# A change to a kernel

A Trainium2 kernel in Tile for eight cores. Each change is traced through the code before it is run; then its result is given, and at the end why.

## The inputs

From the reference program:

~~~python
kernel_name = 'mk_seq_preln_d1_jaxref_r8_923712'
_drawn_inputs = setup_float32
def setup_float32(seed: int=0):
    np.random.seed(seed)
    _w = jnp.asarray
    def _L0_attn_setup():
        import jax, jax.numpy as jnp
        import numpy as np
        D_MODEL = 128
        D_STATE = 16
        D_CONV = 4
        EXPAND = 2
        D_INNER = EXPAND * D_MODEL
        DT_RANK = (D_MODEL + 15) // 16
        BATCH = 2
        SEQLEN = 256
        key = jax.random.key(0)
        ks = jax.random.split(key, 8)
        s = lambda k, shape, scale: jax.random.normal(k, shape, dtype=jnp.float32) * scale
        return {'x': s(ks[0], (BATCH, SEQLEN, D_MODEL), 1.0), 'W_in': s(ks[1], (D_MODEL, 2 * D_INNER), D_MODEL ** (-0.5)), 'conv_w': s(ks[2], (D_INNER, 1, D_CONV), 0.3), 'conv_b': jnp.zeros((D_INNER,), dtype=jnp.float32), 'W_x': s(ks[3], (D_INNER, DT_RANK + 2 * D_STATE), D_INNER ** (-0.5)), 'W_dt': s(ks[4], (DT_RANK, D_INNER), 2.0 * DT_RANK ** (-0.5)), 'b_dt': s(ks[5], (D_INNER,), 0.1), 'A_log': jnp.log(jnp.tile(jnp.arange(1, D_STATE + 1, dtype=jnp.float32), (D_INNER, 1))), 'D': jnp.ones((D_INNER,), dtype=jnp.float32), 'W_out': s(ks[6], (D_INNER, D_MODEL), D_INNER ** (-0.5))}
    _L0_attn_in = _L0_attn_setup()
    def _L0_ffn_setup():
        import jax, jax.numpy as jnp
        import numpy as np
        B, T, C = (4, 256, 128)
        E, FF, TOPK = (8, 256, 2)
        key = jax.random.key(0)
        k1, k2, k3, k4 = jax.random.split(key, 4)
        s_in = 1.0 / np.sqrt(C)
        s_ff = 1.0 / np.sqrt(FF)
        return {'x': jax.random.normal(k1, (B, T, C), dtype=jnp.float32), 'gate_w': jax.random.normal(k2, (E, C), dtype=jnp.float32) * s_in, 'w1': jax.random.normal(k3, (E, FF, C), dtype=jnp.float32) * s_in, 'w2': jax.random.normal(k4, (E, C, FF), dtype=jnp.float32) * s_ff}
    _L0_ffn_in = _L0_ffn_setup()
    _d = {'L0_attn_x': _L0_attn_in['x'], 'L0_attn_W_in': _L0_attn_in['W_in'], 'L0_attn_conv_w': _L0_attn_in['conv_w'], 'L0_attn_conv_b': _L0_attn_in['conv_b'], 'L0_attn_W_x': _L0_attn_in['W_x'], 'L0_attn_W_dt': _L0_attn_in['W_dt'], 'L0_attn_b_dt': _L0_attn_in['b_dt'], 'L0_attn_A_log': _L0_attn_in['A_log'], 'L0_attn_D': _L0_attn_in['D'], 'L0_attn_W_out': _L0_attn_in['W_out'], 'L0_ffn_gate_w': _L0_ffn_in['gate_w'], 'L0_ffn_w1': _L0_ffn_in['w1'], 'L0_ffn_w2': _L0_ffn_in['w2']}
    _x0 = _d['L0_attn_x']
    _d['L0_attn_x'] = jax.random.normal(jax.random.fold_in(jax.random.key(0), 1), (32, 256, 128), dtype=_x0.dtype)
    del _x0
    return _d
def setup_float32(seed=0):
    import zlib
    import numpy as np
    out = dict(_drawn_inputs(seed))
    spreads = {'L0_attn_conv_b': (0.0, 0.1), 'L0_attn_D': (1.0, 0.2)}
    factors = {'L0_attn_b_dt': 3.332}
    for name, (base, spread) in spreads.items():
        noise = np.random.default_rng([zlib.crc32(name.encode()), seed]).standard_normal(out[name].shape)
        drawn = base * np.exp(spread * noise) if base else spread * noise
        out[name] = jnp.asarray(drawn.astype(out[name].dtype))
    for name, factor in factors.items():
        out[name] = (out[name] * factor).astype(out[name].dtype)
    return out
def setup_inputs():
    return {k: jnp.asarray(v).astype(jnp.bfloat16) for k, v in setup_float32(0).items()}
~~~

## The kernel

This version passes the check below.

~~~python
import concourse.bass as bass
import concourse.tile as tile
from concourse import mybir
from contextlib import ExitStack
F32 = mybir.dt.float32
BF = mybir.dt.bfloat16
AF = mybir.ActivationFunctionType
ALU = mybir.AluOpType
ET = mybir.EngineType
PSUM = bass.MemoryType.PSUM
NE = 8
NS = 16
UNITS = [(0, 1), (1, 1), (2, 1), (3, 1)]
def tok(ap, j):
    base = (j // 2) * 256
    return ap[:, base + j % 2:base + 256:2]
def input_shard_spec():
    return {"L0_attn_x": (("core_a", "core_b", "hbm"), None, None)}
def kernel(tc, ins, outs):
    nc = tc.nc
    out = outs[0]
    x_d = ins["L0_attn_x"]
    groups = [list(range(8))]
    nu = len(UNITS)
    with ExitStack() as es:
        cp = es.enter_context(tc.sbuf_pool(name="const", bufs=1))
        hp = es.enter_context(tc.sbuf_pool(name="head", bufs=2))
        wp = es.enter_context(tc.sbuf_pool(name="work", bufs=2))
        dp = es.enter_context(tc.tile_pool(name="dscr", bufs=1, space=bass.MemoryType.DRAM))
        pb = es.enter_context(tc.tile_pool(name="pb", bufs=3, space=PSUM))
        py = es.enter_context(tc.tile_pool(name="py", bufs=2, space=PSUM))
        pm = es.enter_context(tc.tile_pool(name="pm", bufs=3, space=PSUM))
        x_sb = {}
        for u, (s0, ns) in enumerate(UNITS):
            x_sb[u] = cp.tile([128, 2 * ns, 128], BF, name=f"x{u}")
        def load_x(u, eng):
            s0, ns = UNITS[u]
            eng.dma_start(out=x_sb[u][:].rearrange("p (s j) c -> p s (j c)", j=2),
                          in_=x_d[s0:s0 + ns, :, :].rearrange("s (p j) c -> p s (j c)", j=2))
        load_x(0, nc.sync)
        cw1 = cp.tile([1, 1024], BF, name="cw1")
        nc.scalar.dma_start(out=cw1[:], in_=ins["L0_attn_conv_w"][:, :, :].rearrange("d o k -> o (d k)"))
        w_in = cp.tile([128, 512], BF, name="w_in")
        nc.sync.dma_start(out=w_in[:], in_=ins["L0_attn_W_in"][:, :])
        a_log = cp.tile([128, 2, NS], BF, name="a_log")
        nc.scalar.dma_start(out=a_log[:], in_=ins["L0_attn_A_log"][:, :].rearrange("(j p) n -> p j n", p=128))
        smb = cp.tile([6, 128], BF, name="smb")
        w_x = cp.tile([128, 2, 40], BF, name="w_x")
        w_dt = cp.tile([8, 256], BF, name="w_dt")
        load_x(1, nc.sync)
        for i, k in enumerate(["L0_attn_conv_b", "L0_attn_b_dt", "L0_attn_D"]):
            nc.gpsimd.dma_start(out=smb[2 * i:2 * i + 2, :], in_=ins[k][:].rearrange("(j p) -> j p", p=128))
        nc.sync.dma_start(out=w_x[:], in_=ins["L0_attn_W_x"][:, :].rearrange("(j p) n -> p j n", p=128))
        nc.sync.dma_start(out=w_dt[:], in_=ins["L0_attn_W_dt"][:, :])
        load_x(2, nc.sync)
        load_x(3, nc.sync)
        w_out = cp.tile([128, 2, 128], BF, name="w_out")
        gw = cp.tile([8, 128], BF, name="gw")
        w1 = cp.tile([128, NE, 2, 128], BF, name="w1")
        w2 = cp.tile([128, NE, 256], BF, name="w2")
        ones = cp.tile([128, 128], BF, name="ones")
        nc.vector.memset(ones[:], 1.0)
        ident = cp.tile([128, 128], BF, name="ident")
        nc.gpsimd.affine_select(out=ident[:], in_=ones[:], pattern=[[1, 128]], compare_op=ALU.is_equal,
                                fill=0.0, base=0, channel_multiplier=-1)
        mhalf = cp.tile([128, 4], F32, name="mhalf")
        nc.vector.memset(mhalf[:], -0.5)
        eps = cp.tile([128, 1], F32, name="eps")
        nc.vector.memset(eps[:], 1e-5)
        sm = cp.tile([128, 3, 2], F32, name="sm")
        negA = cp.tile([128, 2, NS], F32, name="negA")
        expA = cp.tile([128, 2, NS], F32, name="expA")
        wk = [cp.tile([128, 4, 128], BF, name=f"wk{i}") for i in range(2)]
        dD = cp.tile([128, 2, 128], BF, name="dD")
        wxT = cp.tile([8, 256], BF, name="wxT")
        wxd = cp.tile([128, 2, 256], BF, name="wxd")
        gT = cp.tile([128, 8], BF, name="gT")
        w1T = cp.tile([128, NE, 256], BF, name="w1T")
        w2T = cp.tile([128, NE, 2, 128], BF, name="w2T")
        def warm(n, w=128):
            ps = pm.tile([128, 128], F32, name="ps_w", tag="mm")
            for i in range(n):
                nc.tensor.matmul(ps[:, 0:w], lhsT=ones[:], rhs=ones[:, 0:w], start=True, stop=True)
        S = {}
        for u, (s0, ns) in enumerate(UNITS):
            S[u] = dict(ntt=2 * ns, T=256 * ns, ns=ns, s0=s0, G=2 // ns)
        clk = {"A": 0.0, "V": 0.0, "P": 0.0, "T": 0.0}
        def E(e, dur, dep=0.0):
            clk[e] = max(clk[e], dep) + dur
            return clk[e] + 0.1
        def vec(n, fast=False):
            return 0.068 + n * (0.00052 if fast else 0.00104)
        def act(n, ptr=False):
            return (0.145 if ptr else 0.055) + n * 0.00083
        def pe(n):
            return n * 0.0005
        def act_free(cost):
            if eptr[0] >= NSTEP or gcur[0] < 0:
                return clk["A"] + cost < clk["V"] + (0.6 if gcur[0] < NSTEP else 0.0)
            return eptr[0] - gcur[0] >= 7 and clk["A"] < clk["V"] + 1.0
        def copy(out_, in_, n, dep, force=None):
            if (act_free(act(n) - vec(n)) if force is None else force == "A"):
                nc.scalar.copy(out_, in_)
                return E("A", act(n), dep)
            nc.vector.tensor_copy(out_, in_)
            return E("V", vec(n), dep)
        def ln_stats(u, src, tag, on_act, dep):
            ntt = S[u]["ntt"]
            st = wp.tile([128, ntt, 6], F32, name="st", tag="st" + tag)
            mv = wp.tile([128, ntt, 2], F32, name="mv", tag="mv" + tag)
            for j in range(ntt):
                nc.vector.bn_stats(out=st[:, j, :], in_=src[:, j, :])
            for j in range(ntt):
                nc.vector.bn_aggr(out=mv[:, j, :], in_=st[:, j, :])
            t = E("V", 0.28 * ntt + 0.1, dep)
            rs = wp.tile([128, ntt], F32, name="rstd", tag="rstd" + tag)
            if on_act:
                nc.scalar.activation(out=rs[:], in_=mv[:, :, 1], func=AF.Ln, bias=eps[:])
                nc.scalar.activation(out=rs[:], in_=rs[:], func=AF.Exp, scale=-0.5)
            else:
                nc.vector.tensor_scalar(out=rs[:], in0=mv[:, :, 1], scalar1=1e-5, scalar2=None, op0=ALU.add)
                nc.gpsimd.tensor_tensor(out=rs[:], in0=rs[:], in1=mhalf[:, 0:ntt], op=ALU.pow)
                t = E("P", 1.0, E("V", 0.07))
            return mv, rs, t
        def ln_apply(u, src, dst, mv, rs, dep):
            ntt = S[u]["ntt"]
            for j in range(ntt):
                nc.vector.tensor_scalar(out=dst[:, j, :], in0=src[:, j, :], scalar1=mv[:, j, 0:1],
                                        scalar2=rs[:, j:j + 1], op0=ALU.subtract, op1=ALU.mult)
            return E("V", 0.22 * ntt, dep)
        def head_a(u):
            d = S[u]
            ntt, ns = d["ntt"], d["ns"]
            mv, rs, t = ln_stats(u, x_sb[u], "a", u == 0, 0.0)
            yield t
            xln = hp.tile([128, ntt, 128], BF, name="xln", tag="xln", bufs=2)
            t = ln_apply(u, x_sb[u], xln, mv, rs, t)
            yield t
            xT = hp.tile([128, ns, 260], BF, name=f"xT{u}", bufs=1)
            nc.gpsimd.memset(xT[:, :, 0:4], 0.0)
            ps = pm.tile([128, ns, 256], BF, name="ps_t", tag="mm")
            for j in range(ntt):
                nc.tensor.transpose(ps[:, j // 2, (j % 2) * 128:(j % 2) * 128 + 128], xln[:, j, :], ident[:])
            t = E("T", pe(128 * ntt), t)
            yield t
            nc.vector.tensor_copy(xT[:, :, 4:260].rearrange("p s (q j) -> p s j q", j=2), ps[:].rearrange("p s (j q) -> p s j q", j=2))
            d["xT"] = xT
            yield E("V", vec(256 * ns), t)
        def head_u(u):
            d = S[u]
            ntt, T, ns, xT = d["ntt"], d["T"], d["ns"], d["xT"]
            uu = d["u"] = hp.tile([128, 2, T], BF, name=f"uu{u}", bufs=1)
            for dt in range(2):
                ps = pm.tile([128, T], F32, name="ps_c", tag="mm")
                for k in range(4):
                    nc.tensor.matmul(ps[:].rearrange("p (s t) -> p s t", s=ns), lhsT=wk[dt][:, k, :],
                                     rhs=xT[:, :, 1 + k:257 + k], start=(k == 0), stop=(k == 3))
                t = E("T", pe(4 * T))
                nc.scalar.activation(out=uu[:, dt, :], in_=ps[:], func=AF.Silu, bias=sm[:, 0, dt:dt + 1])
                t = E("A", act(T, True), t)
                yield t
        def head_r(u):
            d = S[u]
            T, ns = d["T"], d["ns"]
            d["rs"] = hp.tile([128, 2, T], BF, name=f"rs{u}", bufs=1)
            for dt in range(2):
                ps = pm.tile([128, T], F32, name="ps_r", tag="mm")
                nc.tensor.matmul(ps[:].rearrange("p (s t) -> p s t", s=ns), lhsT=w_in[:, 256 + dt * 128:384 + dt * 128],
                                 rhs=d["xT"][:, :, 4:260], start=True, stop=True)
                nc.scalar.activation(out=d["rs"][:, dt, :], in_=ps[:], func=AF.Silu)
                t = E("A", act(T), E("T", pe(T)))
                yield 0.0
        def head_x(u):
            d = S[u]
            ntt, T, uu = d["ntt"], d["T"], d["u"]
            psb = pm.tile([128, ntt, NS], F32, name="ps_B", tag="mm")
            for j in range(ntt):
                for dt in range(2):
                    nc.tensor.matmul(psb[:, j, :], lhsT=tok(uu[:, dt, :], j), rhs=w_x[:, dt, 8:24],
                                     start=(dt == 0), stop=(dt == 1))
            t = E("T", 0.08 * ntt)
            ps = pm.tile([NS, T], F32, name="ps_x", tag="mm")
            for dt in range(2):
                nc.tensor.matmul(ps[:], lhsT=w_x[:, dt, 24:40], rhs=uu[:, dt, :], start=(dt == 0), stop=(dt == 1))
            t2 = E("T", pe(2 * T))
            yield t
            bt = d["bt"] = hp.tile([128, ntt, NS], BF, name=f"bt{u}", bufs=1)
            nc.vector.tensor_copy(bt[:], psb[:])
            E("V", 0.12, t)
            d["diag"] = hp.tile([128, ntt, NS, 128], BF, name=f"diag{u}", bufs=1)
            if u > 0:
                pool_q.append((u, diag_all(u, 4)))
            dbc = hp.tile([NS, T], BF, name=f"dbc{u}", bufs=1)
            t = copy(dbc[:], ps[:], T, t2, "V" if u == 0 else None)
            scr = dp.tile([NS, T], BF, name=f"scr{u}")
            nc.sync.dma_start(out=scr[:], in_=dbc[:])
            crep = d["crep"] = hp.tile([128, NS, T], BF, name=f"crep{u}", bufs=1)
            for q in range(4):
                nc.sync.dma_start(out=crep[:, 4 * q:4 * q + 4, :], in_=scr[4 * q:4 * q + 4, :].partition_broadcast(128))
            yield t
        def head_d(u):
            d = S[u]
            T, uu = d["T"], d["u"]
            dl = d["dl_"] = hp.tile([128, 2, T], BF, name=f"dl{u}", bufs=1)
            for dt in range(2):
                ps = pm.tile([128, T], F32, name="ps_d", tag="mm")
                for j in range(2):
                    nc.tensor.matmul(ps[:], lhsT=wxd[:, j, dt * 128:(dt + 1) * 128], rhs=uu[:, j, :], start=(j == 0), stop=(j == 1))
                nc.scalar.activation(out=dl[:, dt, :], in_=ps[:], func=AF.Softplus, bias=sm[:, 1, dt:dt + 1])
                t = E("A", act(T, True), E("T", pe(2 * T)))
                yield t
        def head_e(u):
            d = S[u]
            ntt, T, ns, dl = d["ntt"], d["T"], d["ns"], d["dl_"]
            du = hp.tile([128, 2, T], BF, name="du", tag="du", bufs=1)
            duT = d["duT"] = hp.tile([128, ntt, 256], BF, name=f"duT{u}", bufs=1)
            pst = pm.tile([128, ntt, 256], BF, name="ps_t2", tag="mm")
            for dt in range(2):
                if dt == 1 and u == 0:
                    warm(6)
                nc.vector.tensor_tensor(out=du[:, dt, :], in0=dl[:, dt, :], in1=d["u"][:, dt, :], op=ALU.mult)
                for j in range(ntt):
                    nc.tensor.transpose(pst[:, j, dt * 128:(dt + 1) * 128], tok(du[:, dt, :], j), ident[:])
            for s in range(ns):
                nc.vector.memset(dl[:, :, s * 256:s * 256 + 1], 1e30)
            d["dl"] = dl
            t = E("V", 2 * vec(T, True) + 0.05)
            d["t_dl"] = t
            t = E("T", pe(T * 2), t)
            yield t
            t = copy(duT[:], pst[:], 2 * T, t, "V" if u == 0 else None)
            d["t_duT"] = t
            d["yg"] = hp.tile([128, 2, T], BF, name=f"yg{u}", bufs=1)
            d["ready"] = True
            yield t
        def diag(u, n0, n1):
            d = S[u]
            for j in range(d["ntt"]):
                nc.gpsimd.affine_select(out=d["diag"][:, j, n0:n1, :], in_=d["bt"][:, j, n0:n1, None].to_broadcast([128, n1 - n0, 128]),
                                        pattern=[[0, n1 - n0], [1, 128]], compare_op=ALU.is_equal, fill=0.0, base=0,
                                        channel_multiplier=-1)
                d["t_diag"] = E("P", 0.1 + 0.122 * (n1 - n0))
                if j == d["ntt"] - 1:
                    d["ndiag"] = n1
                yield 0.0
        def diag_all(u, step):
            for n0 in range(0, NS, step):
                yield from diag(u, n0, n0 + step)
        STEPS = []
        for u in range(nu):
            for dt in range(2):
                for n in range(0, NS, S[u]["G"]):
                    STEPS.append((u, dt, n))
        NSTEP = len(STEPS)
        at_, bt_, ht_, yt = {}, {}, {}, {}
        hct = []
        ygq = []
        eptr = [0]
        def emit_exp():
            k = eptr[0]
            u, dt, n = STEPS[k]
            d = S[u]
            T, G = d["T"], d["G"]
            a = wp.tile([128, G, T], F32, name="a", tag="a", bufs=16)
            for i in range(G):
                nc.scalar.activation(out=a[:, i, :], in_=d["dl"][:, dt, :], func=AF.Exp, scale=negA[:, dt, n + i:n + i + 1])
            at_[k] = (a, E("A", G * (0.188 + 0.00083 * T), d["t_dl"]))
            eptr[0] += 1
        def emit_b(g):
            u, dt, n = STEPS[g]
            d = S[u]
            T, G = d["T"], d["G"]
            b = pb.tile([128, 512], F32, name="b", tag="b")
            for i in range(G):
                for j in range(d["ntt"]):
                    nc.tensor.matmul(tok(b[:, i * T:(i + 1) * T], j), lhsT=d["duT"][:, j, dt * 128:(dt + 1) * 128],
                                     rhs=d["diag"][:, j, n + i, :], start=True, stop=True)
            bt_[g] = (b, E("T", 0.25, max(d["t_duT"], d["t_diag"] if d["ndiag"] <= n + G else 0.0)))
        def emit_scan(g):
            h = wp.tile([128, 512], BF, name="h", tag="h", bufs=8)
            print("SC", g, "V %.1f stall a %.1f b %.1f" % (clk["V"], at_[g][1] - clk["V"], bt_[g][1] - clk["V"]), "A %.1f P %.1f T %.1f" % (clk["A"], clk["P"], clk["T"]), "hct", len(hct), "eptr", eptr[0])
            a, ta = at_.pop(g)
            b, tb = bt_.pop(g)
            nc.vector.tensor_tensor_scan(out=h[:], data0=a[:].rearrange("p g t -> p (g t)"), data1=b[:],
                                         initial=0.0, op0=ALU.mult, op1=ALU.add)
            ht_[g] = (h, E("V", 1.12, max(ta, tb)))
        def emit_hc(g):
            u, dt, n = STEPS[g]
            d = S[u]
            hc = wp.tile([128, 512], BF, name="hc", tag="hc", bufs=10)
            h, th = ht_.pop(g)
            if g < NSTEP - 3 and clk["P"] < clk["V"] + PLAG:
                eng = nc.gpsimd
                t = E("P", 1.11, th)
            else:
                eng = nc.vector
                t = E("V", 0.335, th)
            eng.tensor_tensor(out=hc[:], in0=h[:], in1=d["crep"][:, n:n + d["G"], :].rearrange("p g t -> p (g t)"), op=ALU.mult)
            hct.append((g, hc, t))
        def emit_y():
            g, hc, th = hct.pop(0)
            u, dt, n = STEPS[g]
            d = S[u]
            T, G = d["T"], d["G"]
            if n == 0:
                yt[(u, dt)] = py.tile([128, T], F32, name="y", tag="y")
            y = yt[(u, dt)]
            for i in range(G):
                nc.tensor.matmul(y[:], lhsT=ident[:], rhs=hc[:, i * T:(i + 1) * T], start=(n + i == 0), stop=False)
            t = E("T", pe(512), th)
            if n + G == NS:
                nc.tensor.matmul(y[:], lhsT=dD[:, dt, :], rhs=d["u"][:, dt, :], start=False, stop=True)
                t = E("T", pe(T))
                ygq.append((u, dt, t))
        def emit_yg():
            u, dt, t = ygq.pop(0)
            d = S[u]
            nc.vector.tensor_tensor(out=d["yg"][:, dt, :], in0=yt.pop((u, dt))[:], in1=d["rs"][:, dt, :], op=ALU.mult)
            t = E("V", vec(d["T"]), t)
            if dt == 1:
                tasks.append([t, mk_moe(u)])
        def tail_a(u):
            d = S[u]
            ntt, T = d["ntt"], d["T"]
            po = pm.tile([128, ntt, 128], F32, name="ps_o", tag="mm")
            for j in range(ntt):
                for dt in range(2):
                    nc.tensor.matmul(po[:, j, :], lhsT=tok(d["yg"][:, dt, :], j), rhs=w_out[:, dt, :],
                                     start=(dt == 0), stop=(dt == 1))
            t = E("T", pe(256 * ntt))
            yield t
            x1 = d["x1"] = hp.tile([128, ntt, 128], F32, name="x1")
            nc.vector.tensor_tensor(out=x1[:], in0=po[:], in1=x_sb[u][:], op=ALU.add)
            t = E("V", vec(128 * ntt), t)
            mv, rs, t = ln_stats(u, x1, "b", False, t)
            yield t
            xn = hp.tile([128, ntt, 128], BF, name="xn", tag="xln", bufs=2)
            t = ln_apply(u, x1, xn, mv, rs, t)
            yield t
            ps = pm.tile([128, T], BF, name="ps_t3", tag="mm")
            for j in range(ntt):
                nc.tensor.transpose(ps[:, j * 128:(j + 1) * 128], xn[:, j, :], ident[:])
            t = E("T", pe(T), t)
            yield t
            xnT = d["xnT"] = hp.tile([128, T], BF, name="xnT")
            t = copy(xnT[:], ps[:], T, t)
            yield t
            pr = pm.tile([128, ntt, NE], F32, name="ps_g", tag="mm")
            for j in range(ntt):
                nc.tensor.matmul(pr[:, j, :], lhsT=xnT[:, j * 128:(j + 1) * 128], rhs=gT[:], start=True, stop=True)
            d["pr"] = pr
            d["t_pr"] = E("T", 0.06 * ntt, t)
        def router(u):
            d = S[u]
            ntt = d["ntt"]
            sc = wp.tile([128, ntt, NE], F32, name="sc", tag="sc")
            nc.vector.tensor_copy(sc[:], d["pr"][:])
            mx = wp.tile([128, ntt, 8], F32, name="mx", tag="mx")
            rp = wp.tile([128, ntt, 8], F32, name="rp", tag="rp")
            for j in range(ntt):
                nc.vector.max(out=mx[:, j, :], in_=sc[:, j, :])
            ms = wp.tile([128, ntt], F32, name="ms", tag="ms")
            nc.vector.tensor_tensor(out=ms[:], in0=mx[:, :, 0], in1=mx[:, :, 1], op=ALU.add)
            ex = wp.tile([128, ntt, NE], F32, name="ex", tag="ex")
            nc.vector.scalar_tensor_tensor(out=ex[:], in0=ms[:, :, None].to_broadcast([128, ntt, NE]), scalar=-0.5, in1=sc[:],
                                           op0=ALU.mult, op1=ALU.add)
            nc.vector.memset(mx[:, :, 2:8], 3e38)
            d["t_ex"] = E("V", 0.4 + 0.1 * ntt, d["t_pr"])
            for j in range(ntt):
                nc.vector.match_replace(out=rp[:, j, :], in_to_replace=mx[:, j, :], in_values=sc[:, j, :], imm_value=-3e38)
            nc.vector.tensor_tensor(out=rp[:], in0=rp[:], in1=sc[:], op=ALU.not_equal)
            E("V", 0.1 + 0.15 * ntt)
            d.update(ex=ex, rp=rp)
        def gate_act(u):
            d = S[u]
            nc.scalar.activation(out=d["ex"][:], in_=d["ex"][:], func=AF.Tanh)
            d["t_ex"] = E("A", 0.2, d["t_ex"])
        def gate_fin(u):
            d = S[u]
            ex, rp = d["ex"], d["rp"]
            cw = d["cw"] = hp.tile([128, d["ntt"], NE], F32, name="cw")
            nc.vector.tensor_scalar(out=ex[:], in0=ex[:], scalar1=0.5, scalar2=0.5, op0=ALU.mult, op1=ALU.add)
            nc.vector.tensor_tensor(out=cw[:], in0=ex[:], in1=rp[:], op=ALU.mult)
            E("V", 0.25, d["t_ex"])
        def moe(u, free=False):
            d = S[u]
            ntt, T = d["ntt"], d["T"]
            ph, th = (pb, "b") if free else (pm, "mm")
            acc = py.tile([128, ntt, 128], F32, name="acc", tag="y")
            W = 2 if T == 256 else 1
            hs, pe_, ye, tt = {}, {}, {}, {}
            def up(k):
                hk = wp.tile([128, W, 2, T], BF, name="hs", tag="hs", bufs=3)
                for e in range(W * k, W * k + W):
                    hs[e] = hk[:, e - W * k, :, :]
                    for f in range(2):
                        if W == 1 or f == 0:
                            ps = ph.tile([128, W, T], F32, name="ps_h", tag=th)
                        nc.tensor.matmul(ps[:, f % W, :], lhsT=w1T[:, e, f * 128:(f + 1) * 128], rhs=d["xnT"][:], start=True, stop=True)
                        t = E("T", pe(T))
                        if W == 1:
                            nc.scalar.activation(out=hs[e][:, f, :], in_=ps[:, 0, :], func=AF.Silu)
                            tt[k] = E("A", act(T), t)
                    if W == 2:
                        nc.scalar.activation(out=hs[e], in_=ps[:], func=AF.Silu)
                        tt[k] = E("A", act(2 * T), t)
            def down(k):
                pe_[k] = pm.tile([128, ntt, W, 128], F32, name="ps_e", tag="mm")
                for w in range(W):
                    e = W * k + w
                    for j in range(ntt):
                        for f in range(2):
                            nc.tensor.matmul(pe_[k][:, j, w, :], lhsT=hs[e][:, f, j * 128:(j + 1) * 128], rhs=w2T[:, e, f, :],
                                             start=(f == 0), stop=(f == 1))
                    hs.pop(e)
                return E("T", pe(T * 2 * W), tt[k])
            def scale(k, t):
                ye[k] = wp.tile([128, ntt, W, 128], BF, name="ye", tag="ye", bufs=2)
                src = pe_.pop(k)
                if act_free(0.25 * ntt * W - 0.6):
                    for j in range(ntt):
                        for w in range(W):
                            nc.scalar.activation(out=ye[k][:, j, w, :], in_=src[:, j, w, :], func=AF.Copy, scale=d["cw"][:, j, W * k + w:W * k + w + 1])
                    return E("A", 0.25 * ntt * W, t)
                nc.vector.tensor_tensor(out=ye[k][:], in0=src[:], in1=d["cw"][:, :, W * k:W * k + W, None].to_broadcast([128, ntt, W, 128]), op=ALU.mult)
                return E("V", vec(512), t)
            K = NE // W
            up(0)
            router(u)
            gate_act(u)
            up(1)
            t = down(0)
            yield t
            gate_fin(u)
            for k in range(K):
                t = scale(k, t)
                if k + 2 < K:
                    up(k + 2)
                if k + 1 < K:
                    t2 = down(k + 1)
                yield max(t, t2) if k + 1 < K else t
                y_ = ye.pop(k)
                for w in range(W):
                    nc.tensor.matmul(acc[:], lhsT=ident[:], rhs=y_[:, :, w, :], start=(k == 0 and w == 0), stop=(k == K - 1 and w == W - 1))
                E("T", pe(512), t)
                if k + 1 < K:
                    t = t2
            ob = d["ob"] = hp.tile([128, ntt, 128], BF, name="ob")
            t = clk["T"] + 0.1
            yield t
            nc.vector.tensor_tensor(out=ob[:], in0=acc[:], in1=d["x1"][:], op=ALU.add)
            E("V", vec(128 * ntt), t)
        def send(u):
            d = S[u]
            ntt, ns, s0 = d["ntt"], d["ns"], d["s0"]
            ev = cp.tile([128, 8, ntt * 128], BF, name=f"ev{u}")
            ob = d["ob"]
            with tc.collective(replica_groups=groups, shared_outs=[ev[:]], sems=1) as cc:
                (rv,) = cc.sems
                cc.remote_dma_broadcast_einops(ev[:], ob[:].rearrange("p j c -> p (j c)"), remote_sem=rv, repeat="R p f -> S p R f")
                cc.wait_inc(rv, 16, acquire=[ev[:]])
            ov = out[:, :, :].rearrange("(r s) l c -> r s l c", r=8)
            for s in range(ns):
                nc.sync.dma_start(out=ov[:, s0 + s, :, :].rearrange("r (p j) c -> p r (j c)", j=2),
                                  in_=ev[:, :, s * 256:(s + 1) * 256])
        def setup_a():
            nc.scalar.preload_act_table_set("natural_log_exp_and_others")
        def setup_b():
            nc.scalar.activation(out=expA[:], in_=a_log[:], func=AF.Exp)
            nc.scalar.preload_act_table(AF.Silu)
        def setup_k():
            for dt in range(2):
                pc = pm.tile([128, 128, 4], F32, name="ps_cw", tag="mm")
                nc.tensor.matmul(pc[:].rearrange("p d k -> p (d k)"), lhsT=ones[0:1, :], rhs=cw1[:, dt * 512:(dt + 1) * 512], start=True, stop=True)
                nc.vector.tensor_tensor(out=wk[dt][:], in0=pc[:].rearrange("p d k -> p k d"), in1=w_in[:, None, dt * 128:(dt + 1) * 128].to_broadcast([128, 4, 128]), op=ALU.mult)
                yield 0.0
        def setup_s():
            pg = pm.tile([128, 6], BF, name="ps_sm", tag="mm")
            nc.tensor.transpose(pg[:], smb[:], ident[0:6, 0:6])
            nc.vector.tensor_copy(sm[:].rearrange("p i j -> p (i j)"), pg[:])
        def setup_x():
            pg = pm.tile([8, 256], BF, name="ps_wx", tag="mm")
            for j in range(2):
                nc.tensor.transpose(pg[:, j * 128:(j + 1) * 128], w_x[:, j, 0:8], ident[:])
            nc.vector.tensor_copy(wxT[:], pg[:])
            yield 0.0
            px = pm.tile([128, 2, 256], F32, name="ps_wxd", tag="mm")
            for j in range(2):
                nc.tensor.matmul(px[:, j, :], lhsT=wxT[:, j * 128:(j + 1) * 128], rhs=w_dt[:], start=True, stop=True)
            nc.vector.tensor_copy(wxd[:], px[:])
            yield 0.0
        def setup_c():
            nc.sync.dma_start(out=w_out[:], in_=ins["L0_attn_W_out"][:, :].rearrange("(j p) c -> p j c", p=128))
            nc.sync.dma_start(out=gw[:], in_=ins["L0_ffn_gate_w"][:, :])
            nc.sync.dma_start(out=w1[:], in_=ins["L0_ffn_w1"][:, :, :].rearrange("e (j p) c -> p e j c", p=128))
            nc.sync.dma_start(out=w2[:], in_=ins["L0_ffn_w2"][:, :, :].rearrange("e c f -> c e f"))
        def setup_w():
            pg = pm.tile([128, 8], BF, name="ps_gt", tag="mm")
            nc.tensor.transpose(pg[:], gw[:], ident[0:8, 0:8])
            nc.scalar.copy(gT[:], pg[:])
            E("A", 0.2)
            yield 0.0
            for q in range(4):
                ps = pm.tile([128, 2, 256], BF, name="ps_w1", tag="mm")
                for i in range(2):
                    for f in range(2):
                        nc.tensor.transpose(ps[:, i, f * 128:(f + 1) * 128], w1[:, 2 * q + i, f, :], ident[:])
                t = copy(w1T[:, 2 * q:2 * q + 2, :], ps[:], 512, E("T", pe(512)))
                yield t
            for q in range(4):
                ps = pm.tile([128, 2, 2, 128], BF, name="ps_w2", tag="mm")
                for i in range(2):
                    for f in range(2):
                        nc.tensor.transpose(ps[:, i, f, :], w2[:, 2 * q + i, f * 128:(f + 1) * 128], ident[:])
                t = copy(w2T[:, 2 * q:2 * q + 2, :, :], ps[:], 512, E("T", pe(512)))
                yield t
        def run(gn):
            for _ in gn:
                pass
        def table(*_):
            E("A", 1.283)
        def tail_warm(n):
            if gcur[0] >= NSTEP:
                warm(n)
        def mk_moe(u):
            last = u == nu - 1
            yield from tail_a(u)
            while not done_w:
                yield "wait"
            yield ("burst", 8)
            if u < nu - 2:
                nc.scalar.preload_act_table(AF.Silu)
                table()
            yield from moe(u, last)
            if u < nu - 2:
                table()
            yield "end"
            send(u)
        done_w = []
        def mk_first():
            setup_c()
            yield ("burst", B1)
            table()
            yield from head_r(0)
            yield from head_u(1)
            hx = head_x(1)
            yield next(hx)
            yield from head_r(1)
            table()
            yield from hx
            yield from head_d(1)
            table()
            yield "end"
            yield from head_e(1)
            sw = setup_w()
            yield next(sw)
            for v in (2, 3):
                if "xT" not in S[v]:
                    yield from head_a(v)
            yield ("burst", B2)
            table()
            for v in (2, 3):
                yield from head_u(v)
                hx = head_x(v)
                yield next(hx)
                yield from head_r(v)
                if v == 3:
                    table()
                yield from hx
            yield from head_d(2)
            yield from head_d(3)
            table()
            yield "end"
            yield from head_e(2)
            yield from head_e(3)
            for t in sw:
                yield "wait"
            done_w.append(1)
        PLAG = 1.5
        B1, B2 = 5, 4
        burst = [None]
        silu_set = [False]
        gcur = [-1]
        tasks = []
        pool_q = []
        def advance(task):
            r = next(task[1], "done")
            if r == "done":
                tasks.remove(task)
                return False
            print("DBG", gcur[0], eptr[0], {k: round(v, 1) for k, v in clk.items()}, task[1].__name__, r, [x.gi_frame.f_lineno for x in [task[1].gi_yieldfrom] if x is not None and x.gi_frame])
            if r == "wait":
                task[0] = 0.0
                return False
            if r == "end":
                burst[0] = None
                r = 0.0
            if isinstance(r, tuple):
                task.append(r[1])
                r = 0.0
            task[0] = r
            return True
        def pump(task, now):
            while True:
                if len(task) > 2:
                    if burst[0] is None and (eptr[0] == NSTEP or eptr[0] - gcur[0] >= task[2] or "dl" not in S[STEPS[eptr[0]][0]]):
                        burst[0] = task
                        task.pop()
                    else:
                        return
                if task[0] > now:
                    return
                if not advance(task):
                    return
        def can_exp():
            return eptr[0] < NSTEP and "dl" in S[STEPS[eptr[0]][0]]
        with tc.manual_schedule(engines={ET.Activation, ET.PE, ET.DVE, ET.Pool}):
            warm(24)
            setup_a()
            ha = head_a(0)
            next(ha)
            setup_b()
            sk = setup_k()
            next(ha)
            next(sk)
            warm(8)
            next(ha)
            next(ha)
            run(sk)
            run(ha)
            setup_s()
            warm(4)
            h1 = head_a(1)
            hu = head_u(0)
            next(hu)
            next(h1)
            next(hu)
            sx = setup_x()
            next(sx)
            next(h1)
            run(sx)
            run(h1)
            run(hu)
            run(head_x(0))
            run(diag(0, 0, 2))
            warm(8)
            nc.vector.tensor_scalar(out=negA[:], in0=expA[:], scalar1=-1.0, scalar2=None, op0=ALU.mult)
            for dt in range(2):
                nc.vector.tensor_scalar(out=dD[:, dt, :], in0=ident[:], scalar1=sm[:, 2, dt:dt + 1], scalar2=None, op0=ALU.mult)
            run(head_d(0))
            warm(4)
            nc.scalar.preload_act_table(AF.Exp)
            run(head_e(0))
            warm(4)
            run(diag(0, 2, 4))
            for e in clk:
                clk[e] = 0.0
            S[0].update(t_dl=0.0, t_duT=0.0, t_diag=0.0, ndiag=4)
            pool_q.append((0, (x for n0 in range(4, 16, 2) for x in diag(0, n0, n0 + 2))))
            tasks.append([1.2, mk_first()])
            bptr = 0
            g = 0
            while g < NSTEP or ht_ or hct or ygq:
                gcur[0] = g
                now = clk["V"]
                if burst[0] is None:
                    while can_exp() and eptr[0] - g < 15 and (clk["A"] < now + 1.2 or eptr[0] <= g + 1):
                        emit_exp()
                if eptr[0] == NSTEP and not silu_set[0]:
                    silu_set[0] = True
                    nc.scalar.preload_act_table(AF.Silu)
                    table()
                for task in list(tasks):
                    pump(task, now)
                while pool_q and clk["P"] < now + 0.6:
                    if next(pool_q[0][1], "done") == "done":
                        pool_q.pop(0)
                while bptr < min(g + 3, NSTEP):
                    u, dt, n = STEPS[bptr]
                    if bptr > g and not S[u].get("ready"):
                        break
                    while not S[u].get("ready"):
                        cand = [t for t in tasks if len(t) == 2 or burst[0] is None]
                        task = min(cand, key=lambda t: t[0])
                        if len(task) > 2:
                            burst[0] = task
                            task.pop()
                        if not advance(task):
                            task[0] = max(t[0] for t in tasks) + 1e-3
                    while S[u].get("ndiag", 0) < n + S[u]["G"]:
                        if next(pool_q[0][1], "done") == "done":
                            pool_q.pop(0)
                    emit_b(bptr)
                    bptr += 1
                if g < NSTEP:
                    while eptr[0] <= g:
                        emit_exp()
                    emit_scan(g)
                    if g - 1 >= 0:
                        emit_hc(g - 1)
                elif g - 1 in ht_:
                    emit_hc(g - 1)
                now = clk["V"]
                while hct and (hct[0][2] + 0.3 <= now or g >= NSTEP or len(hct) > 7):
                    emit_y()
                while ygq and (ygq[0][2] <= now or g >= NSTEP):
                    emit_yg()
                g += 1
            gcur[0] = NSTEP
            while tasks:
                task = min(tasks, key=lambda t: t[0])
                if len(task) > 2:
                    if burst[0] is None or burst[0] is task:
                        burst[0] = task
                        task.pop()
                    else:
                        task[0] = min(t[0] for t in tasks if t is not task) + 1e-3
                        continue
                advance(task)
~~~

## The check

Each version is built for the chip and then run in the instruction-level simulator with its race detector on. The run must end, and the outputs must be finite and agree with the reference within bounds. A version can fail by a data race, a semaphore race, a deadlock, NaN or inf, wrong values, a read of memory that it has not written, or a refusal by the build. The simulator fills memory that was never written with NaN and refuses most reads of bytes that still belong to an earlier tile. Tile gives a tile its slot at its first write; tiles of one tag take their slots in the order in which the code first writes them, while other ready work may be reordered; a deadlock over slots is found when the kernel is built.

## Change 1, to the kernel above

~~~diff
--- before.py
+++ after.py
@@ -157,8 +157,8 @@
                                      rhs=xT[:, :, 1 + k:257 + k], start=(k == 0), stop=(k == 3))
                 t = E("T", pe(4 * T))
                 nc.scalar.activation(out=uu[:, dt, :], in_=ps[:], func=AF.Silu, bias=sm[:, 0, dt:dt + 1])
-                t = E("A", act(T, True), t)
-                yield t
+                d["t_u"] = E("A", act(T, True), t)
+                yield clk["A"] - 0.8
         def head_r(u):
             d = S[u]
             T, ns = d["T"], d["ns"]
@@ -169,10 +169,11 @@
                                  rhs=d["xT"][:, :, 4:260], start=True, stop=True)
                 nc.scalar.activation(out=d["rs"][:, dt, :], in_=ps[:], func=AF.Silu)
                 t = E("A", act(T), E("T", pe(T)))
-                yield 0.0
+                yield clk["A"] - 0.8
         def head_x(u):
             d = S[u]
             ntt, T, uu = d["ntt"], d["T"], d["u"]
+            yield d["t_u"]
             psb = pm.tile([128, ntt, NS], F32, name="ps_B", tag="mm")
             for j in range(ntt):
                 for dt in range(2):
@@ -201,17 +202,19 @@
         def head_d(u):
             d = S[u]
             T, uu = d["T"], d["u"]
+            yield d["t_u"]
             dl = d["dl_"] = hp.tile([128, 2, T], BF, name=f"dl{u}", bufs=1)
             for dt in range(2):
                 ps = pm.tile([128, T], F32, name="ps_d", tag="mm")
                 for j in range(2):
                     nc.tensor.matmul(ps[:], lhsT=wxd[:, j, dt * 128:(dt + 1) * 128], rhs=uu[:, j, :], start=(j == 0), stop=(j == 1))
                 nc.scalar.activation(out=dl[:, dt, :], in_=ps[:], func=AF.Softplus, bias=sm[:, 1, dt:dt + 1])
-                t = E("A", act(T, True), E("T", pe(2 * T)))
-                yield t
+                t = d["t_dl"] = E("A", act(T, True), E("T", pe(2 * T)))
+                yield clk["A"] - 0.8
         def head_e(u):
             d = S[u]
             ntt, T, ns, dl = d["ntt"], d["T"], d["ns"], d["dl_"]
+            yield d["t_dl"]
             du = hp.tile([128, 2, T], BF, name="du", tag="du", bufs=1)
             duT = d["duT"] = hp.tile([128, ntt, 256], BF, name=f"duT{u}", bufs=1)
             pst = pm.tile([128, ntt, 256], BF, name="ps_t2", tag="mm")
@@ -258,6 +261,9 @@
         eptr = [0]
         def emit_exp():
             k = eptr[0]
+            if burst[0] is not None and not silu_set[0]:
+                table()
+                table()
             u, dt, n = STEPS[k]
             d = S[u]
             T, G = d["T"], d["G"]
@@ -278,7 +284,7 @@
             bt_[g] = (b, E("T", 0.25, max(d["t_duT"], d["t_diag"] if d["ndiag"] <= n + G else 0.0)))
         def emit_scan(g):
             h = wp.tile([128, 512], BF, name="h", tag="h", bufs=8)
-            print("SC", g, "V %.1f stall a %.1f b %.1f" % (clk["V"], at_[g][1] - clk["V"], bt_[g][1] - clk["V"]), "A %.1f P %.1f T %.1f" % (clk["A"], clk["P"], clk["T"]), "hct", len(hct), "eptr", eptr[0])
+            print("SC", g, "V %.1f stall a %.1f b %.1f" % (clk["V"], at_[g][1] - clk["V"], bt_[g][1] - clk["V"]), "A %.1f P %.1f T %.1f" % (clk["A"], clk["P"], clk["T"]), "hct", len(hct), "eptr", eptr[0], "B" if burst[0] else "-")
             a, ta = at_.pop(g)
             b, tb = bt_.pop(g)
             nc.vector.tensor_tensor_scan(out=h[:], data0=a[:].rearrange("p g t -> p (g t)"), data1=b[:],
@@ -329,7 +335,7 @@
                                      start=(dt == 0), stop=(dt == 1))
             t = E("T", pe(256 * ntt))
             yield t
-            x1 = d["x1"] = hp.tile([128, ntt, 128], F32, name="x1")
+            x1 = d["x1"] = hp.tile([128, ntt, 128], F32, name=f"x1{u}", bufs=1)
             nc.vector.tensor_tensor(out=x1[:], in0=po[:], in1=x_sb[u][:], op=ALU.add)
             t = E("V", vec(128 * ntt), t)
             mv, rs, t = ln_stats(u, x1, "b", False, t)
@@ -342,7 +348,7 @@
                 nc.tensor.transpose(ps[:, j * 128:(j + 1) * 128], xn[:, j, :], ident[:])
             t = E("T", pe(T), t)
             yield t
-            xnT = d["xnT"] = hp.tile([128, T], BF, name="xnT")
+            xnT = d["xnT"] = hp.tile([128, T], BF, name=f"xnT{u}", bufs=1)
             t = copy(xnT[:], ps[:], T, t)
             yield t
             pr = pm.tile([128, ntt, NE], F32, name="ps_g", tag="mm")
@@ -378,7 +384,7 @@
         def gate_fin(u):
             d = S[u]
             ex, rp = d["ex"], d["rp"]
-            cw = d["cw"] = hp.tile([128, d["ntt"], NE], F32, name="cw")
+            cw = d["cw"] = hp.tile([128, d["ntt"], NE], F32, name=f"cw{u}", bufs=1)
             nc.vector.tensor_scalar(out=ex[:], in0=ex[:], scalar1=0.5, scalar2=0.5, op0=ALU.mult, op1=ALU.add)
             nc.vector.tensor_tensor(out=cw[:], in0=ex[:], in1=rp[:], op=ALU.mult)
             E("V", 0.25, d["t_ex"])
@@ -445,7 +451,7 @@
                 E("T", pe(512), t)
                 if k + 1 < K:
                     t = t2
-            ob = d["ob"] = hp.tile([128, ntt, 128], BF, name="ob")
+            ob = d["ob"] = hp.tile([128, ntt, 128], BF, name=f"ob{u}", bufs=1)
             t = clk["T"] + 0.1
             yield t
             nc.vector.tensor_tensor(out=ob[:], in0=acc[:], in1=d["x1"][:], op=ALU.add)
@@ -543,17 +549,14 @@
             table()
             yield from head_r(0)
             yield from head_u(1)
-            hx = head_x(1)
-            yield next(hx)
             yield from head_r(1)
             table()
-            yield from hx
             yield from head_d(1)
             table()
             yield "end"
+            yield from head_x(1)
             yield from head_e(1)
-            sw = setup_w()
-            yield next(sw)
+            tasks.append([0.0, mk_w()])
             for v in (2, 3):
                 if "xT" not in S[v]:
                     yield from head_a(v)
@@ -561,23 +564,22 @@
             table()
             for v in (2, 3):
                 yield from head_u(v)
-                hx = head_x(v)
-                yield next(hx)
                 yield from head_r(v)
-                if v == 3:
-                    table()
-                yield from hx
+            table()
             yield from head_d(2)
             yield from head_d(3)
             table()
             yield "end"
+            yield from head_x(2)
             yield from head_e(2)
+            yield from head_x(3)
             yield from head_e(3)
-            for t in sw:
+        def mk_w():
+            for t in setup_w():
                 yield "wait"
             done_w.append(1)
         PLAG = 1.5
-        B1, B2 = 5, 4
+        B1, B2 = 7, 8
         burst = [None]
         silu_set = [False]
         gcur = [-1]
~~~

### Trace

1. The diff in order.
 - `head_u`: stores `d["t_u"]`, yields `clk["A"] - 0.8`. Host scheduling numbers only.
 - `head_r`: yields the same kind of number.
 - `head_x`, `head_d`, `head_e`: each gains a first yield (`t_u`, `t_u`, `t_dl`) before its first tile.
 - `emit_exp`: two `table()` calls when a burst is open.
 - Print text in `emit_scan`.
 - `x1`, `xnT`, `cw`, `ob`: from tags with two slots to one tile per unit, in `hp`.
 - `mk_first`: `head_x` is no longer split around `head_r`; it runs after `"end"`. `setup_w` moves to the new task `mk_w`.
 - `B1, B2` go from 5, 4 to 7, 8.

2. New names. `emit_exp` reads `burst`, `silu_set` and `table`, all bound in `kernel` before the first call, which comes inside the main loop. `table` emits no instruction; it calls `E("A", 1.283)`. `mk_w` is bound when the loop runs. `t_u` is set by the `next(hu)` calls before `run(head_x(0))`, and in `mk_first` by `head_u(u)` before `head_d(u)`. `t_dl` is set in `head_d` before `head_e(u)` reads it. For unit 0 `run` discards the yielded numbers, so the prologue emits the same instructions.

3. Space. The new tiles cost 4 × (1024 + 512 + 64 + 512) = 8448 bytes per partition against 4224 before. Const is about 44.6 KB (`ev` 16384, `w1`, `w2`, `w1T`, `w2T` 4096 each). Head is about 100.9 KB (`diag` 32768, `crep` 32768). Work is about 44.1 KB (`a` 16384). The sum is near 189.7 KB against about 208 KiB: about 23000 bytes spare. PSUM stays at 3 + 2 + 3 = 8 banks.

4. Does the larger `B1` let `emit_yg` read `d["rs"]` of unit 0 before `head_r(0)` makes it? This needs the host clock. One exp step costs 2 × 0.4005 = 0.801.
 - g=0: now 0, two exps, A 1.6, scan ends V 2.02.
 - g=1: eptr 5, lead 4; `mk_first` reaches `("burst", 7)` and waits. V 3.14.
 - g=2: eptr 6. g=3: eptr 7, V 5.38. g=4: eptr 9, lead 5, V 6.50.
 - g=5: eptr 10, V 7.62. g=6: eptr 12, V 8.74. g=7: eptr 13; the scan waits for its b at 9.02, V 10.14.
 - g=8: A 10.41 < 11.34, exps 13 and 14; eptr 15, lead 7.

 `pump` opens the burst at g=8 and `head_r(0)` emits its first half there. The y of step 7 comes later: `emit_hc(7)` runs during g=8 after the pump. Thus `rs[:, 0, :]` is written before `in1=d["rs"][:, dt, :]`. Had the threshold been missed at g=8, the pump at g=9 or `"dl" not in S[...]` at eptr 16 comes next, so the margin is narrow but present. The second half follows when now reaches 12.77, long before step 15.

5. Late `head_x`: are `bt`, `diag` and `crep` written before use? `emit_b` requires `S[u].get("ready")`, set at the end of `head_e(u)`, which follows all of `head_x(u)` in `mk_first`. `head_x` also appends `diag_all` to `pool_q` before that, so the `ndiag` loop has a generator to pull. `crep` DMAs are emitted in `head_x`, and `hc` of that unit comes after `emit_scan`. Tile draws the data edges from there.

6. `mk_w`. Each step of `setup_w` allocates a "mm" tile, transposes, copies it out, then yields; it holds nothing across a yield. `done_w.append(1)` follows its last step, and `mk_moe` stays in `while not done_w` until then. So `gT`, copied in the first step, must precede `rhs=gT[:]` in `tail_a`: `tail_a(0)` starts after y of step 15. `mk_w` is appended right after `head_e(1)`, which is forced by g=16 at the latest, and the resume to append it precedes `mk_moe(0)` in the task list. The y of step 15 is emitted around g=17, and `tail_a` needs several further yields before `gT`. `w1T` and `w2T` are used only past `done_w`.

7. "mm" slots, three. Holders across yields: `head_x` two (`ps_B`, `ps_x`), `head_a` one, `head_e` one, `tail_a` one (then `pr` until `router`), `moe` one (`pe_[k]`). Can demand reach four and close a cycle?
 Burst 2 opens near g=25, by lead 8 or at eptr 32, and ends near g=31. `mk_moe(0)` then holds `pr`. `head_x(2)` may stop holding two. `dl` of unit 2 is not yet set, so `mk_moe(0)` can take the burst at once: `up(0)` wants a fourth slot.
 PE then waits, but `router(0)` emits `nc.vector.tensor_copy(sc[:], d["pr"][:])` next on DVE, and nothing ahead of it on DVE needs that PE write. `pr` is freed, ACT drains each `ps_h`, and `down(0)` takes the same slot. `scale(0)` frees it before `up(2)`. One rotating slot suffices.

8. `head_x(3)` beside `pe_[k]` and `tail_a(1)`'s `po` is the other four. `po` would block PE; the next pump visits `mk_first` first and emits the `bt` copy on DVE. The scan in between reads a b emitted up to two steps earlier (`min(g + 3, NSTEP)`), so DVE reaches that copy. No cycle follows.
 At the end `pr` of units 2 and 3 plus `pe_` of unit 1 make three, and each `up(k + 2)` follows `scale(k)`.

9. Tag "y", two slots: one `acc` plus one y. `ob` reads `acc` before `"end"`, and bursts exclude each other, so two `acc` never coexist. A next y waits for `emit_yg`, issued at the end of the loop pass. Forced exps with the two `table()` charges lengthen the clock steps, which makes `ygq[0][2] <= now` easier.

10. Forced loop at g=32: `cand` admits the burst owner and plain tasks; a "wait" task gets a later time, so `mk_first` advances. Exps inside a Silu burst switch tables; the Trainium skill's ScalarE page says the compiler places a load before every activation that needs one.

11. Weighing. Arithmetic, operands and dtypes are unchanged. The one-tile-per-unit change removes reuse waits. The riskiest points are the "mm" demand of four, closed by the `sc` copy in `router`, and `rs` of unit 0, closed by the burst at g=8. The forecast is a pass, with remaining doubt on slot deadlock.

Verdict before the run: it passes the check (chance of passing: 80 in 100).

### Result

The version passed the check.

## Why change 1 passed

A near version deadlocked:

~~~text
concourse.bass_interp.DeadlockException: Deadlock detected!
Tile x1_1624 (needed by I-1625, InstTensorTensor from kernel.py::339) is waiting for a slot of tag 'x1' (without tag= or offset=, a tile's tag is its name) of pool 'head' (bufs=2); all of that tag's slots are held by x1_1214, x1_779.
Tile b_1654 (needed by I-1655, InstMatmult from kernel.py::282) is waiting for a slot of tag 'b' (without tag= or offset=, a tile's tag is its name) of pool 'pb' (bufs=3); all of that tag's slots are held by b_1584, b_1610, b_1635.
If the tiles on a line above must be live at the same time, raise bufs= for their tag or give some of them another tag.
[cut]
~~~

From that version to this one:

~~~diff
--- before.py
+++ after.py
@@ -336,5 +336,5 @@
             t = E("T", pe(256 * ntt))
             yield t
-            x1 = d["x1"] = hp.tile([128, ntt, 128], F32, name="x1")
+            x1 = d["x1"] = hp.tile([128, ntt, 128], F32, name=f"x1{u}", bufs=1)
             nc.vector.tensor_tensor(out=x1[:], in0=po[:], in1=x_sb[u][:], op=ALU.add)
             t = E("V", vec(128 * ntt), t)
@@ -349,5 +349,5 @@
             t = E("T", pe(T), t)
             yield t
-            xnT = d["xnT"] = hp.tile([128, T], BF, name="xnT")
+            xnT = d["xnT"] = hp.tile([128, T], BF, name=f"xnT{u}", bufs=1)
             t = copy(xnT[:], ps[:], T, t)
             yield t
@@ -385,5 +385,5 @@
             d = S[u]
             ex, rp = d["ex"], d["rp"]
-            cw = d["cw"] = hp.tile([128, d["ntt"], NE], F32, name="cw")
+            cw = d["cw"] = hp.tile([128, d["ntt"], NE], F32, name=f"cw{u}", bufs=1)
             nc.vector.tensor_scalar(out=ex[:], in0=ex[:], scalar1=0.5, scalar2=0.5, op0=ALU.mult, op1=ALU.add)
             nc.vector.tensor_tensor(out=cw[:], in0=ex[:], in1=rp[:], op=ALU.mult)
@@ -452,5 +452,5 @@
                 if k + 1 < K:
                     t = t2
-            ob = d["ob"] = hp.tile([128, ntt, 128], BF, name="ob")
+            ob = d["ob"] = hp.tile([128, ntt, 128], BF, name=f"ob{u}", bufs=1)
             t = clk["T"] + 0.1
             yield t
@@ -557,6 +557,5 @@
             yield from head_x(1)
             yield from head_e(1)
-            sw = setup_w()
-            yield next(sw)
+            tasks.append([0.0, mk_w()])
             for v in (2, 3):
                 if "xT" not in S[v]:
@@ -576,5 +575,6 @@
             yield from head_x(3)
             yield from head_e(3)
-            for t in sw:
+        def mk_w():
+            for t in setup_w():
                 yield "wait"
             done_w.append(1)
~~~

The easiest break is a `tail_a` that runs ahead of its unit's `moe`. In `mk_moe`, `tail_a(u)` writes `x1` first. Only then come `while not done_w` and `("burst", 8)`. The last reader of `x1` is the `ob` add at the end of `moe`, so several units can hold a live `x1`.

The near version kept two slots. Its message has `x1_1624` waiting while `x1_779` and `x1_1214` hold both. By creation order these are likely units 2, 0 and 1. The third add sits on DVE ahead of the later `ob` add that would free a slot, so DVE waits on work behind it. Scans queued behind it cannot free `b` slots, which fits the waiting `b_1654`.

The version that passed uses `name=f"x1{u}", bufs=1`: each unit owns its slot and no such wait exists. `name=f"xnT{u}"` does the same for `xnT`, a later tile of the tail.

`mk_w` also lets `setup_w` advance on each pump. In the near version its remaining steps followed `head_e(3)`, which likely kept `done_w` empty for long; no line of the message shows this. The kernel before the change also has the two-slot lines and the late `setup_w`, and it passes; its smaller `B1, B2 = 5, 4` and earlier bursts likely finished `moe(0)` first. The slot rule comes from the message and the stated check.

On a chip. No chip run of this version is shown, and a pass in the simulator leaves that open.

The trace in hindsight. The forecast was right, but on partial grounds. Step 11 says "removes reuse waits" and never asks how many `x1` tiles live while bursts are delayed, the risk the near version shows. Steps 7 and 8 looked for a slot cycle in "mm" instead.

Step 8 is false in "the next pump visits `mk_first` first and emits the `bt` copy": `pump` returns on `if task[0] > now`, so a visit need not emit it.

Recounted, these counts of steps 3 and 4 hold: 8448 against 4224 bytes, b of step 7 at 9.02, burst opened at g=8 with lead 7. The g=25 and g=31 of step 7 are estimates. The pass settles the doubt over slot deadlock in the build, including "mm" and "y".

To carry over. When a change delays the consumer stage of a hand-ordered pipeline (larger burst thresholds, a later gate), count for each tag how many units' tiles are live between the producer and the last reader, and compare with `bufs`.
